# A change to a kernel

A Trainium2 kernel in Tile for eight cores. Each change is traced through the code before it is run; then its result is given, and at the end why.

## The inputs

From the reference program:

~~~python
kernel_name = 'mk_flamingo_gated_d1_seqx_r8_1472a2'
~~~

The reference program's inputs, by name, type and shape, before any split over the cores:

~~~text
x: bfloat16 [4, 256, 256]
ctx_2048: bfloat16 [4, 1601, 256]
g_xattn: bfloat16 [1]
g_ffn: bfloat16 [1]
L0_xattn_Wq: bfloat16 [256, 256]
L0_xattn_bq: bfloat16 [256]
L0_xattn_Wkv: bfloat16 [256, 512]
L0_xattn_bkv: bfloat16 [512]
L0_xattn_Wp: bfloat16 [256, 256]
L0_xattn_bp: bfloat16 [256]
L0_ffn_router_w: bfloat16 [64, 256]
L0_ffn_gate_up_proj: bfloat16 [64, 128, 256]
L0_ffn_down_proj: bfloat16 [64, 256, 64]
L0_ffn_shared_gate_w: bfloat16 [64, 256]
L0_ffn_shared_up_w: bfloat16 [64, 256]
L0_ffn_shared_down_w: bfloat16 [256, 64]
L0_ffn_shared_expert_gate_w: bfloat16 [1, 256]
~~~

## The kernel

This version passes the check below. Parts that the changes do not touch are left out, as marked.

~~~python
import math
import concourse.bass as bass
import concourse.tile as tile
from concourse import mybir
f32 = mybir.dt.float32
bf16 = mybir.dt.bfloat16
f16 = mybir.dt.float16
ALU = mybir.AluOpType
ACT = mybir.ActivationFunctionType
AX = mybir.AxisListType
PSUM = bass.MemoryType.PSUM
AXES = ("core_a", "core_b", "hbm")
RG = [list(range(8))]
NK = 6404
NCH = 51
QB = 256
NQB = 4
# ... lines 18 to 23 stand in the diff
        "L0_xattn_bq": (AXES,),
        "L0_ffn_gate_up_proj": (AXES, None, None),
        "L0_ffn_down_proj": (AXES, None, None),
    }
def rg_of(c):
    if c < 48:
        return c % 4, c // 4
    return 0, 12 + (c - 48)
def kernel(tc, ins, outs):
    nc = tc.nc
    out = outs[0]
    x = ins["x"][:, :, :].flatten_outer_dims()
    ctx = ins["ctx_2048"][:, :, :].flatten_outer_dims()
    from contextlib import ExitStack
    with ExitStack() as es:
        cp = es.enter_context(tc.tile_pool(name="const", bufs=1))
        wk = es.enter_context(tc.tile_pool(name="work", bufs=2))
        ep = es.enter_context(tc.tile_pool(name="ep", bufs=3))
        pp = es.enter_context(tc.tile_pool(name="ps", bufs=1, space=PSUM))
        def ps_mx2(shape=(128, 1024), dt=f32):
            return pp.tile(list(shape), dt, tag="mx2", name="mx2")
        def ps_mx1(shape=(128, 512), dt=f32):
            return pp.tile(list(shape), dt, tag="mx1", name="mx1")
        def ps_st2(shape=(128, 1024), dt=f32):
            return pp.tile(list(shape), dt, tag="st2", name="st2")
        def ps_st1(shape=(128, 512), dt=f32):
            return pp.tile(list(shape), dt, tag="st1", name="st1")
        def ps_acc(shape=(128, 512), dt=f32):
            return pp.tile(list(shape), dt, tag="acc", name="acc")
        def ps_misc(shape=(128, 512), dt=f32):
            return pp.tile(list(shape), dt, tag="misc", name="misc")
        pid = nc.sync.partition_id()
        x_nat = cp.tile([128, 8, 256], bf16, name="x_nat")
        nc.sync.dma_start(out=x_nat[:], in_=x.rearrange("(t p) c -> p t c", p=128))
        wq = cp.tile([128, 2, 32], bf16, name="wq")
        nc.scalar.dma_start(out=wq[:], in_=ins["L0_xattn_Wq"][:, :].rearrange("(k p) n -> p k n", p=128))
        wkv = cp.tile([128, 2, 2, 32], bf16, name="wkv")
        wkv_src = ins["L0_xattn_Wkv"][:, :].rearrange("(k p) n -> p k n", p=128)
        nc.sync.dma_start(out=wkv[:, :, 0, :], in_=wkv_src[:, :, bass.ds(pid * 32, 32)])
        nc.sync.dma_start(out=wkv[:, :, 1, :], in_=wkv_src[:, :, bass.ds(pid * 32 + 256, 32)])
        bias_kv = cp.tile([1, 2, 32], bf16, name="bias_kv")
        bkv_src = ins["L0_xattn_bkv"][:].unsqueeze(0)
        nc.sync.dma_start(out=bias_kv[:, 0, :], in_=bkv_src[:, bass.ds(pid * 32, 32)])
        nc.sync.dma_start(out=bias_kv[:, 1, :], in_=bkv_src[:, bass.ds(pid * 32 + 256, 32)])
        bias_q = cp.tile([1, 32], bf16, name="bias_q")
        nc.scalar.dma_start(out=bias_q[:], in_=ins["L0_xattn_bq"][:].unsqueeze(0))
        cxs = []
        ctx_main = ctx[0:6400, :].rearrange("(p c) f -> p c f", p=128)
        for b in range(7):
            lo, hi = b * 8, min(b * 8 + 8, 50)
            cxp = wk.tile([128, 8, 256], bf16, name="cxp", bufs=4)
            nc.sync.dma_start(out=cxp[:, 0:hi - lo, :], in_=ctx_main[:, lo:hi, :])
            cxs.append(cxp)
        cx4 = cp.tile([128, 256], bf16, name="cx4")
        nc.gpsimd.memset(cx4[:], 0.0)
        nc.sync.dma_start(out=cx4[0:4, :], in_=ctx[6400:6404, :])
        gts = cp.tile([128, 2, 1], bf16, name="gts")
        nc.scalar.dma_start(out=gts[:, 0, :], in_=ins["g_xattn"][:].unsqueeze(0).partition_broadcast(128) if False else ins["g_xattn"][:].unsqueeze(0).to_broadcast([128, 1]))
        nc.scalar.dma_start(out=gts[:, 1, :], in_=ins["g_ffn"][:].unsqueeze(0).to_broadcast([128, 1]))
        wp = cp.tile([32, 8, 256], bf16, name="wp")
# ... lines 84 to 91 stand in the diff
            for e in range(2):
                for gu in range(2):
                    nc.scalar.dma_start(out=gun[e * 64:(e + 1) * 64, gu, p, :], in_=gu_src[2 * p + e, gu * 64:(gu + 1) * 64, :])
        dn = cp.tile([128, 2, 8, 64], bf16, name="dn")
        for k in range(2):
            nc.scalar.dma_start(out=dn[:, k], in_=ins["L0_ffn_down_proj"][:, k * 128:(k + 1) * 128, :].rearrange("e p i -> p e i"))
        rwn = cp.tile([65, 256], bf16, name="rwn")
        nc.scalar.dma_start(out=rwn[0:64, :], in_=ins["L0_ffn_router_w"][:, :])
        nc.scalar.dma_start(out=rwn[64:65, :], in_=ins["L0_ffn_shared_expert_gate_w"][:, :])
        sgun = cp.tile([128, 256], bf16, name="sgun")
        nc.scalar.dma_start(out=sgun[0:64, :], in_=ins["L0_ffn_shared_gate_w"][:, :])
        nc.scalar.dma_start(out=sgun[64:128, :], in_=ins["L0_ffn_shared_up_w"][:, :])
        sdn = cp.tile([128, 2, 64], bf16, name="sdn")
        nc.scalar.dma_start(out=sdn[:], in_=ins["L0_ffn_shared_down_w"][:, :].rearrange("(k p) i -> p k i", p=128))
        identf = cp.tile([128, 128], f32, name="identf")
        nc.gpsimd.memset(identf[:], 1.0)
        nc.gpsimd.affine_select(out=identf[:], in_=identf[:], compare_op=ALU.is_equal, fill=0.0, base=0, pattern=[[-1, 128]], channel_multiplier=1)
        identb = cp.tile([128, 128], bf16, name="identb")
        nc.gpsimd.tensor_copy(identb[:], identf[:])
        identh = cp.tile([128, 128], f16, name="identh")
        nc.gpsimd.tensor_copy(identh[:], identf[:])
        onesb = cp.tile([128, 128], bf16, name="onesb")
        nc.gpsimd.memset(onesb[:], 1.0)
        onesh = cp.tile([128, 32], f16, name="onesh")
        nc.gpsimd.memset(onesh[:], 1.0)
        ones4 = cp.tile([1, 128], bf16, name="ones4")
        nc.gpsimd.memset(ones4[:], 0.0)
        nc.gpsimd.memset(ones4[:, 0:4], 1.0)
        sel = cp.tile([128, 2, 32], f32, name="sel")
        nc.gpsimd.memset(sel[:], 0.0)
        for h in range(2):
            for j in range(4):
                nc.gpsimd.tensor_copy(sel[32 * j:32 * j + 32, h, 16 * h:16 * h + 16], identf[32 * j:32 * j + 32, 32 * j + 16 * h:32 * j + 16 * h + 16])
        esel = cp.tile([64, 4096], bf16, name="esel")
        nc.gpsimd.memset(esel[:], 1.0)
        nc.gpsimd.affine_select(out=esel[:], in_=esel[:], compare_op=ALU.is_ge, fill=0.0, base=0, pattern=[[1, 4096]], channel_multiplier=-64)
        nc.gpsimd.affine_select(out=esel[:], in_=esel[:], compare_op=ALU.is_ge, fill=0.0, base=63, pattern=[[-1, 4096]], channel_multiplier=64)
        c1024 = cp.tile([128, 1], f16, name="c1024")
        nc.gpsimd.memset(c1024[:], 1024.0)
        c127 = cp.tile([128, 1], f32, name="c127")
        nc.gpsimd.memset(c127[:], -0.5)
        tg = cp.tile([128, 2], f32, name="tg")
        nc.scalar.activation(tg[:].unsqueeze(2), gts[:], ACT.Tanh)
        xT = cp.tile([128, 8, 2, 128], bf16, name="xT")
        for g in range(2):
            pt = ps_st2((128, 1024), bf16)
            for t4 in range(4):
                for k in range(2):
                    nc.tensor.transpose(pt[:, (t4 * 2 + k) * 128:(t4 * 2 + k + 1) * 128], x_nat[:, g * 4 + t4, k * 128:(k + 1) * 128], identb[:])
            nc.scalar.copy(xT[:, g * 4:(g + 1) * 4, :, :].rearrange("p t k n -> p (t k n)"), pt[:])
        st6 = cp.tile([128, 8, 6], f32, name="st6")
        mv = cp.tile([128, 8, 2], f32, name="mv")
        for t in range(8):
            nc.vector.bn_stats(st6[:, t, :], x_nat[:, t, :])
        for t in range(8):
            nc.vector.bn_aggr(mv[:, t, :], st6[:, t, :])
        ve = cp.tile([128, 8], f32, name="ve")
        nc.vector.tensor_scalar(out=ve[:], in0=mv[:, :, 1], scalar1=1e-5, scalar2=None, op0=ALU.add)
        rstd = cp.tile([128, 8], f32, name="rstd")
        nc.gpsimd.tensor_tensor(out=rstd[:], in0=ve[:], in1=c127[:].to_broadcast([128, 8]), op=ALU.pow)
        rs4 = cp.tile([128, 8], f32, name="rs4")
        nc.vector.tensor_scalar(out=rs4[:], in0=rstd[:], scalar1=0.25, scalar2=None, op0=ALU.mult)
        pq = ps_acc((128, 512))
        for t in range(8):
            for k in range(2):
                nc.tensor.matmul(pq[:, t * 32:(t + 1) * 32], lhsT=xT[:, t, k, :], rhs=wq[:, k, :], start=(k == 0), stop=(k == 1))
        for k in range(2):
            nc.tensor.matmul(pq[:, 256:288], lhsT=onesb[:], rhs=wq[:, k, :], start=(k == 0), stop=(k == 1))
        nc.tensor.matmul(pq[:, 288:320], lhsT=onesb[0:1, :], rhs=bias_q[:], start=True, stop=True)
        cb = cp.tile([128, 64], f32, name="cb")
        nc.scalar.copy(cb[:], pq[:, 256:320])
        q0 = wk.tile([128, 8, 32], f32, name="q0")
        nc.vector.tensor_tensor(out=q0[:], in0=cb[:, 0:32].unsqueeze(1).to_broadcast([128, 8, 32]), in1=mv[:, :, 0:1].to_broadcast([128, 8, 32]), op=ALU.mult)
        nc.vector.tensor_tensor(out=q0[:], in0=pq[:, 0:256].rearrange("p (t n) -> p t n", t=8), in1=q0[:], op=ALU.subtract)
        nc.vector.tensor_tensor(out=q0[:], in0=q0[:], in1=rs4[:].unsqueeze(2).to_broadcast([128, 8, 32]), op=ALU.mult)
        nc.vector.scalar_tensor_tensor(out=q0[:], in0=cb[:, 32:64].unsqueeze(1).to_broadcast([128, 8, 32]), scalar=0.25, in1=q0[:], op0=ALU.mult, op1=ALU.add)
        def quant(dst, src, dims, tagp):
            sh = [128] + dims
            mxv = wk.tile(sh, f32, name=tagp + "m")
            nc.vector.tensor_reduce(out=mxv[:], in_=src, axis=AX.X, op=ALU.max, apply_absolute_value=True)
            sc = wk.tile(sh, f32, name=tagp + "s")
            nc.vector.tensor_scalar(out=sc[:], in0=mxv[:], scalar1=1.0 / 127.0, scalar2=1e-8, op0=ALU.mult, op1=ALU.max)
            rc = wk.tile(sh, f32, name=tagp + "r")
            nc.vector.reciprocal(rc[:], sc[:])
            t1 = wk.tile(sh + [16], f32, name=tagp + "t")
            nc.vector.tensor_tensor(out=t1[:], in0=src, in1=rc[:].unsqueeze(len(sh)).to_broadcast(sh + [16]), op=ALU.mult)
            nc.vector.tensor_scalar(out=t1[:], in0=t1[:], scalar1=MAGIC, scalar2=-MAGIC, op0=ALU.add, op1=ALU.add)
            nc.vector.tensor_scalar(out=t1[:], in0=t1[:], scalar1=-127.0, scalar2=127.0, op0=ALU.max, op1=ALU.min)
            nc.vector.tensor_tensor(out=dst, in0=t1[:], in1=sc[:].unsqueeze(len(sh)).to_broadcast(sh + [16]), op=ALU.mult)
        qaug = cp.tile([128, 8, 2, 4, 32], f16, name="qaug")
        nc.gpsimd.memset(qaug[:], 0.0)
        nc.gpsimd.memset(qaug[:, :, :, :, 18:19], 1.0)
        quant(qaug[:].rearrange("p t h r c -> p (t h) r c")[:, :, 0, 0:16], q0[:].rearrange("p t (h d) -> p (t h) d", h=2), [16], "qq")
        for r in range(1, 4):
            nc.gpsimd.tensor_copy(qaug[:].rearrange("p t h r c -> p (t h) r c")[:, :, r, 0:16], qaug[:].rearrange("p t h r c -> p (t h) r c")[:, :, 0, 0:16])
        QT1 = [cp.tile([128, 1024], f16, name=f"QT1_{h}") for h in range(2)]
        QT2 = [cp.tile([128, 1024], f16, name=f"QT2_{h}") for h in range(2)]
        def qtranspose(dst, pst, t, h):
            nc.tensor.transpose(pst, qaug[:, t, h, :, :].rearrange("p r c -> p (r c)"), identh[:])
        for h in range(2):
            pt = ps_st2((128, 1024), f16)
            for t in range(8):
                qtranspose(None, pt[:, t * 128:(t + 1) * 128], t, h)
            nc.scalar.copy(QT1[h][:], pt[:])
        kaug = cp.tile([128, 2, NCH, 32], f16, name="kaug")
# ... lines 197 to 201 left out
        KT = [cp.tile([128, 1920], f16, name=f"KT{h}") for h in range(2)]
        for b in range(7):
            c0, c1 = b * 8, min(b * 8 + 8, NCH)
            nb = c1 - c0
            pkv = ps_mx1((128, 8, 2, 32))
            cxT = wk.tile([128, 8, 2, 128], bf16, name="cxT")
            for g0 in range(0, nb, 4):
                g1 = min(g0 + 4, nb)
                pt = ps_st2((128, 4, 2, 128), bf16)
                for c in range(g0, g1):
                    cc = c0 + c
                    src = cxs[cc // 8][:, cc % 8, :] if cc < 50 else cx4[:]
                    for k in range(2):
                        nc.tensor.transpose(pt[:, c - g0, k, :], src[:, k * 128:(k + 1) * 128], identb[:])
                if (g0 // 4) % 2 == 0:
                    nc.scalar.copy(cxT[:, g0:g1], pt[:, 0:g1 - g0])
                else:
                    nc.vector.tensor_copy(cxT[:, g0:g1], pt[:, 0:g1 - g0])
            for c in range(nb):
                bl = ones4 if c0 + c == 50 else onesb
                nc.tensor.matmul(pkv[:, c], lhsT=bl[0:1, :], rhs=bias_kv[:], start=True, stop=False)
                for k in range(2):
                    nc.tensor.matmul(pkv[:, c], lhsT=cxT[:, c, k, :], rhs=wkv[:, k], start=False, stop=(k == 1))
            nc.scalar.copy(vraw[:, c0:c1, :], pkv[:, 0:nb, 1, :])
            kf = wk.tile([128, 2, 8, 16], f32, name="kf")
            nc.scalar.copy(kf[:, :, 0:nb, :], pkv[:, 0:nb, 0, :].rearrange("p c (h d) -> p h c d", h=2))
            quant(kaug[:, :, c0:c1, 0:16], kf[:, :, 0:nb, :], [2, nb], f"kq{nb}")
        for h in range(2):
            for g in range(2):
                pt = ps_st1((128, 6, 128), f16)
                for i in range(6):
                    c = (g * 6 + i) * 4
                    nc.tensor.transpose(pt[:, i, :], kaug[:, h, c:c + 4, :].rearrange("p c n -> p (c n)"), identh[:])
                nc.scalar.copy(KT[h][:, g * 768:(g + 1) * 768], pt[:].rearrange("p i n -> p (i n)"))
            pt = ps_st1((32, 3, 128), f16)
            for i in range(3):
                nc.tensor.transpose(pt[:, i, :], kaug[:, h, 48 + i, :], identh[:])
            nc.scalar.copy(KT[h][0:32, 1536:1920], pt[:].rearrange("p i n -> p (i n)"))
        vm = cp.tile([128, 32], f32, name="vm")
        nc.vector.tensor_reduce(out=vm[:], in_=vraw[:].rearrange("p c n -> p n c"), axis=AX.X, op=ALU.max, apply_absolute_value=True)
        pv = ps_misc((128, 512))
        nc.tensor.transpose(pv[0:32, 0:128], vm[:], identf[:])
        vmx = cp.tile([32, 1], f32, name="vmx")
        nc.vector.tensor_reduce(out=vmx[:], in_=pv[0:32, 0:128], axis=AX.X, op=ALU.max)
        sv = cp.tile([32, 1], f32, name="sv")
        nc.vector.tensor_scalar(out=sv[:], in0=vmx[:], scalar1=1.0 / 127.0, scalar2=1e-8, op0=ALU.mult, op1=ALU.max)
        rv = cp.tile([32, 1], f32, name="rv")
        nc.vector.reciprocal(rv[:], sv[:])
        rvb = cp.tile([32, 128], f32, name="rvb")
        nc.vector.tensor_scalar(out=rvb[:], in0=identf[0:32, :], scalar1=0.0, scalar2=rv[:], op0=ALU.mult, op1=ALU.add)
        nc.tensor.matmul(pv[:, 128:160], lhsT=rvb[:], rhs=identf[0:32, 0:32], start=True, stop=True)
        rvv = cp.tile([128, 32], f32, name="rvv")
        nc.vector.tensor_copy(rvv[:], pv[:, 128:160])
        nc.gpsimd.tensor_tensor(out=vraw[:], in0=vraw[:], in1=rvv[:].unsqueeze(1).to_broadcast([128, NCH, 32]), op=ALU.mult)
        nc.vector.tensor_scalar(out=vraw[:], in0=vraw[:], scalar1=MAGIC, scalar2=-MAGIC, op0=ALU.add, op1=ALU.add)
        vi = cp.tile([128, NCH, 32], f16, name="vi")
        nc.vector.tensor_scalar(out=vi[:], in0=vraw[:], scalar1=-127.0, scalar2=127.0, op0=ALU.max, op1=ALU.min)
        for c in range(NCH):
            nc.tensor.matmul(pv[0:32, 160:161], lhsT=vi[:, c, :], rhs=c1024[:], start=(c == 0), stop=(c == NCH - 1))
        corr = cp.tile([32, 1], f32, name="corr")
        nc.vector.tensor_copy(corr[:], pv[0:32, 160:161])
        wsend = cp.tile([128, 3072], bf16, name="wsend")
        wall = cp.tile([128, 8, 3072], bf16, name="wall")
        for gu in range(2):
            pt = ps_st2((128, 2, 4, 128), bf16)
            for k in range(2):
                for p in range(4):
                    nc.tensor.transpose(pt[:, k, p, :], gun[:, gu, p, k * 128:(k + 1) * 128], identb[:])
            nc.scalar.copy(wsend[:, gu * 1024:(gu + 1) * 1024], pt[:].rearrange("p k q n -> p (k q n)"))
        pt = ps_st2((128, 4, 2, 128), bf16)
        for p in range(4):
            for k in range(2):
                nc.tensor.transpose(pt[:, p, k, :], dn[:, k, 2 * p:2 * p + 2, :].rearrange("p e i -> p (e i)"), identb[:])
        nc.scalar.copy(wsend[:, 2048:3072], pt[:].rearrange("p q k n -> p (q k n)"))
        with tc.collective(replica_groups=RG, shared_outs=[wall[:]], sems=1) as cc:
            inc = cc.remote_dma_broadcast_einops(wall[:], wsend[:], remote_sem=cc.sems[0], repeat="R p f -> S p R f")
            cc.wait_inc(cc.sems[0], inc, acquire=[wall[:]])
        rwT = cp.tile([128, 2, 65], f32, name="rwT")
        sgT = cp.tile([128, 2, 128], bf16, name="sgT")
        sdT = cp.tile([64, 256], bf16, name="sdT")
        pt = ps_misc((128, 1024), bf16)
        for k in range(2):
            nc.tensor.transpose(pt[:, k * 66:k * 66 + 65], rwn[:, k * 128:(k + 1) * 128], identb[0:65, 0:65])
            nc.tensor.transpose(pt[:, 256 + k * 128:256 + (k + 1) * 128], sgun[:, k * 128:(k + 1) * 128], identb[:])
            nc.tensor.transpose(pt[0:64, 512 + k * 128:512 + (k + 1) * 128], sdn[:, k, :], identb[:])
# ... lines 287 to 471 stand in the diff
~~~

## The check

Each version is built for the chip and then run in the instruction-level simulator with its race detector on. The run must end, and the outputs must be finite and agree with the reference within bounds. A version can fail by a data race, a semaphore race, a deadlock, NaN or inf, wrong values, a read of memory that it has not written, or a refusal by the build. The simulator fills memory that was never written with NaN and refuses most reads of bytes that still belong to an earlier tile. Tile gives a tile its slot at its first write; tiles of one tag take their slots in the order in which the code first writes them, while other ready work may be reordered; a deadlock over slots is found when the kernel is built.

## Change 1, to the kernel above

~~~diff
--- before.py
+++ after.py
@@ -18,6 +18,7 @@
 MAGIC = 12582912.0
 LN255 = math.log(255.0)
 PAD = -30000.0
+TAILS = [(0, 96), (768, 32)]
 def input_shard_spec():
     return {
         "L0_xattn_Wq": (None, AXES),
@@ -84,8 +85,11 @@
         nc.scalar.dma_start(out=wp[:], in_=ins["L0_xattn_Wp"][:, :].rearrange("(r p) f -> p r f", p=32))
         bp = cp.tile([1, 256], bf16, name="bp")
         nc.scalar.dma_start(out=bp[:], in_=ins["L0_xattn_bp"][:].unsqueeze(0))
-        xmine = cp.tile([128, 256], bf16, name="xmine")
-        nc.sync.dma_start(out=xmine[:], in_=x[bass.ds(pid * 128, 128), :])
+        xmine = []
+        for gi, (tok0, n) in enumerate(TAILS):
+            xm = cp.tile([n, 256], bf16, name=f"xmine{gi}")
+            nc.sync.dma_start(out=xm[:], in_=x[bass.ds(pid * n + tok0, n), :])
+            xmine.append(xm)
         gu_src = ins["L0_ffn_gate_up_proj"][:, :, :]
         gun = cp.tile([128, 2, 4, 256], bf16, name="gun")
         for p in range(4):
@@ -287,185 +291,275 @@
         nc.scalar.copy(rwT[:], pt[:, 0:132].rearrange("p (k n) -> p k n", k=2)[:, :, 0:65])
         nc.scalar.copy(sgT[:].rearrange("p k n -> p (k n)"), pt[:, 256:512])
         nc.scalar.copy(sdT[:], pt[0:64, 512:768])
-        pay = cp.tile([32, 1024], bf16, name="pay")
+        pay = [cp.tile([32, 8 * n], bf16, name=f"pay{gi}") for gi, (_, n) in enumerate(TAILS)]
         pmax = cp.tile([128, 2, 8, 9], f32, name="pmax")
         nm = cp.tile([128, 2, 8], f32, name="nm")
-        def pass1(qb, h):
+        units = [(qb, h) for qb in range(NQB) for h in range(2)]
+        def p1_steps(qb, h):
+            steps = []
+            lt = lambda j, t: QT1[h][32 * j:32 * j + 16, t * 128:(t + 1) * 128]
+            kt = lambda j, a, b: KT[h][32 * j:32 * j + 16, a:b]
             for t in (2 * qb, 2 * qb + 1):
-                lt = lambda j: QT1[h][32 * j:32 * j + 16, t * 128:(t + 1) * 128]
-                kt = lambda j, a, b: KT[h][32 * j:32 * j + 16, a:b]
                 for g in range(4):
-                    two = ps_mx2()
-                    one = ps_mx1()
-                    for s in range(3):
-                        b = 3 * g + s
-                        j, blk = b % 4, b // 4
-                        dst = two[:, s * 512:(s + 1) * 512] if s < 2 else one[:]
-                        nc.tensor.matmul(dst, lhsT=lt(j), rhs=kt(j, blk * 512, (blk + 1) * 512), start=True, stop=True)
-                    nc.vector.tensor_reduce(out=pmax[:, h, t, 2 * g:2 * g + 1], in_=two[:], axis=AX.X, op=ALU.max)
-                    nc.vector.tensor_reduce(out=pmax[:, h, t, 2 * g + 1:2 * g + 2], in_=one[:], axis=AX.X, op=ALU.max)
+                    st = {}
+                    def f2(t=t, g=g, st=st):
+                        st["two"] = two = ps_mx2()
+                        for q in range(2):
+                            b = 3 * g + q
+                            j, blk = (b + 2) % 4, b // 4
+                            nc.tensor.matmul(two[:, q * 512:(q + 1) * 512], lhsT=lt(j, t), rhs=kt(j, blk * 512, (blk + 1) * 512), start=True, stop=True)
+                        nc.vector.tensor_reduce(out=pmax[:, h, t, 2 * g:2 * g + 1], in_=two[:], axis=AX.X, op=ALU.max)
+                    def f1(t=t, g=g, st=st):
+                        one = ps_mx1()
+                        b = 3 * g + 2
+                        j, blk = (b + 2) % 4, b // 4
+                        nc.tensor.matmul(one[:], lhsT=lt(j, t), rhs=kt(j, blk * 512, (blk + 1) * 512), start=True, stop=True)
+                        nc.vector.tensor_reduce(out=pmax[:, h, t, 2 * g + 1:2 * g + 2], in_=one[:], axis=AX.X, op=ALU.max)
+                    steps.append((f2, f1))
+            def r2():
+                t = 2 * qb
+                two = ps_mx2()
+                nc.tensor.matmul(two[:, 0:260], lhsT=lt(0, t), rhs=kt(0, 1536, 1796), start=True, stop=True)
+                nc.vector.tensor_reduce(out=pmax[:, h, t, 8:9], in_=two[:, 0:260], axis=AX.X, op=ALU.max)
+            def r1():
+                t = 2 * qb + 1
                 one = ps_mx1()
-                nc.tensor.matmul(one[:, 0:260], lhsT=lt(0), rhs=kt(0, 1536, 1796), start=True, stop=True)
+                nc.tensor.matmul(one[:, 0:260], lhsT=lt(0, t), rhs=kt(0, 1536, 1796), start=True, stop=True)
                 nc.vector.tensor_reduce(out=pmax[:, h, t, 8:9], in_=one[:, 0:260], axis=AX.X, op=ALU.max)
-            ts = slice(2 * qb, 2 * qb + 2)
-            nc.vector.tensor_reduce(out=nm[:, h, ts], in_=pmax[:, h, ts, :], axis=AX.X, op=ALU.max, negate=True)
-            nb4 = nm[:, h, ts].unsqueeze(2).to_broadcast([128, 2, 4])
-            nc.vector.tensor_scalar(out=qaug[:, ts, h, :, 16], in0=nb4, scalar1=LN255, scalar2=None, op0=ALU.add)
-            nc.vector.scalar_tensor_tensor(out=qaug[:, ts, h, :, 17], in0=nb4, scalar=LN255, in1=qaug[:, ts, h, :, 16], op0=ALU.add, op1=ALU.subtract)
+                ts = slice(2 * qb, 2 * qb + 2)
+                nc.vector.tensor_reduce(out=nm[:, h, ts], in_=pmax[:, h, ts, :], axis=AX.X, op=ALU.max, negate=True)
+                nb4 = nm[:, h, ts].unsqueeze(2).to_broadcast([128, 2, 4])
+                nc.vector.tensor_scalar(out=qaug[:, ts, h, :, 16], in0=nb4, scalar1=LN255, scalar2=None, op0=ALU.add)
+                nc.vector.scalar_tensor_tensor(out=qaug[:, ts, h, :, 17], in0=nb4, scalar=LN255, in1=qaug[:, ts, h, :, 16], op0=ALU.add, op1=ALU.subtract)
+            steps.append((r2, r1))
+            return steps
+        def qt2(qb, h):
             pt = ps_misc((128, 256), f16)
             for t2 in range(2):
                 qtranspose(None, pt[:, t2 * 128:(t2 + 1) * 128], 2 * qb + t2, h)
             nc.vector.tensor_copy(QT2[h][:, qb * QB:(qb + 1) * QB], pt[:])
         pairs = [((j, 2 * b), (j, 2 * b + 1)) for b in range(6) for j in range(4)]
+        groups = [pairs[3 * g:3 * g + 3] for g in range(8)] + [[((0, 12), (0, 13)), ((0, 14),)]]
         accS = {}
-        def pass2(qb, h):
-            acc = ps_acc()
-            cnt = [0]
-            def kmm(lhsT, rhs, col):
-                cj = cnt[0] % 4
-                nc.tensor.matmul(acc[32 * cj:32 * cj + lhsT.shape[1], col:col + 256], lhsT=lhsT, rhs=rhs, start=(cnt[0] < 4), stop=True, skip_group_check=True)
-                cnt[0] += 1
+        ust = {}
+        def st_fill(u, g, part):
+            qb, h = units[u]
             qs = slice(qb * QB, (qb + 1) * QB)
-            for g in range(9):
-                two, one = ps_st2(), ps_st1()
-                if g < 8:
-                    grp = pairs[3 * g:3 * g + 3]
-                else:
-                    grp = [((0, 12), (0, 13)), ((0, 14),)]
-                chunks = []
-                for s, pr in enumerate(grp):
-                    for e, (j, i) in enumerate(pr):
-                        dst = (two[:, s * 512 + e * 256:s * 512 + (e + 1) * 256] if s < 2 else one[:, e * 256:(e + 1) * 256])
-                        nc.tensor.matmul(dst, lhsT=KT[h][32 * j:32 * j + 32, i * 128:(i + 1) * 128], rhs=QT2[h][32 * j:32 * j + 32, qs], start=True, stop=True)
-                        chunks.append(4 * i + j if i < 12 else 36 + i)
-                n = len(chunks) * 256
-                E = ep.tile([128, 1536], f16, name="E")
-                R = ep.tile([128, 1536], f16, name="R")
-                n2 = min(n, 1024)
-                nc.scalar.activation(E[:, 0:n2], two[:, 0:n2], ACT.Exp)
-                if n > 1024:
-                    nc.scalar.activation(E[:, 1024:n], one[:, 0:n - 1024], ACT.Exp)
-                nc.gpsimd.tensor_scalar(out=R[:, 0:n], in0=E[:, 0:n], scalar1=1.0, scalar2=1024.0, op0=ALU.mult, op1=ALU.add)
-                for s, c in enumerate(chunks):
-                    kmm(onesh[:], E[:, s * 256:(s + 1) * 256], 256)
-                for s, c in enumerate(chunks):
-                    kmm(vi[:, c, :], R[:, s * 256:(s + 1) * 256], 0)
-            a = wk.tile([128, 512], f32, name=f"accS{h}", bufs=1)
-            nc.scalar.copy(a[:], acc[:])
-            accS[h] = a
+            grp = groups[g]
+            d = ust.setdefault((u, g), {})
+            if part == 0:
+                d["E"] = ep.tile([128, 1536], f16, name="E")
+                d["chunks"] = [4 * i + j if i < 12 else 36 + i for pr in grp for (j, i) in pr]
+            dst = ps_st2() if part == 0 else ps_st1()
+            sub = grp[0:2] if part == 0 else grp[2:3]
+            if g == 8:
+                sub = grp[0:1] if part == 0 else grp[1:2]
+            n = 0
+            for pr in sub:
+                for (j, i) in pr:
+                    nc.tensor.matmul(dst[:, n:n + 256], lhsT=KT[h][32 * j:32 * j + 32, i * 128:(i + 1) * 128], rhs=QT2[h][32 * j:32 * j + 32, qs], start=True, stop=True)
+                    n += 256
+            off = 0 if part == 0 else (1024 if g < 8 else 512)
+            nc.scalar.activation(d["E"][:, off:off + n], dst[:, 0:n], ACT.Exp)
+            if part == 1:
+                nn = off + n
+                d["R"] = ep.tile([128, 1536], f16, name="R")
+                nc.gpsimd.tensor_scalar(out=d["R"][:, 0:nn], in0=d["E"][:, 0:nn], scalar1=1.0, scalar2=1024.0, op0=ALU.mult, op1=ALU.add)
+        def accmm(u, g, which):
+            if u not in accS:
+                accS[u] = [ps_acc(), 0]
+            acc = accS[u][0]
+            d = ust[(u, g)]
+            src = d["E"] if which == 0 else d["R"]
+            for q, c in enumerate(d["chunks"]):
+                cj = accS[u][1] % 4
+                col = 256 if which == 0 else 0
+                nc.tensor.matmul(acc[32 * cj:32 * cj + 32, col:col + 256], lhsT=onesh[:] if which == 0 else vi[:, c, :], rhs=src[:, q * 256:(q + 1) * 256], start=(accS[u][1] < 4), stop=True, skip_group_check=True)
+                accS[u][1] += 1
+        def acc_out(u):
+            a = wk.tile([128, 512], f32, name=f"accS{units[u][1]}", bufs=1)
+            nc.scalar.copy(a[:], accS[u][0][:])
+            accS[u].append(a)
         def finish(qb):
-            po = ps_misc((128, 512))
+            po = ps_misc() if qb < 3 else ps_st1()
             for h in range(2):
-                nc.tensor.matmul(po[0:32, :], lhsT=sel[:, h, :], rhs=accS[h][:], start=(h == 0), stop=(h == 1))
+                nc.tensor.matmul(po[0:32, :], lhsT=sel[:, h, :], rhs=accS[2 * qb + h][2][:], start=(h == 0), stop=(h == 1))
             r = wk.tile([32, 256], f32, name="fr")
             nc.vector.reciprocal(r[:], po[0:32, 256:512])
             nc.vector.tensor_scalar(out=r[:], in0=r[:], scalar1=1e-8, scalar2=sv[:], op0=ALU.max, op1=ALU.mult)
-            nc.vector.scalar_tensor_tensor(out=pay[:, qb * QB:(qb + 1) * QB], in0=po[0:32, 0:256], scalar=corr[:], in1=r[:], op0=ALU.subtract, op1=ALU.mult)
-        units = [(qb, h) for qb in range(NQB) for h in range(2)]
-        pass1(*units[0])
-        for u, (qb, h) in enumerate(units):
-            if u + 1 < len(units):
-                pass1(*units[u + 1])
-            pass2(qb, h)
-            if h == 1:
-                finish(qb)
-        NT = 128
-        orecv = cp.tile([32, 8, NT], bf16, name="orecv")
-        with tc.collective(replica_groups=RG, shared_outs=[orecv[:]], sems=1) as cc:
-            inc = cc.remote_dma_broadcast_einops(orecv[:], pay[:], remote_sem=cc.sems[0], rearrange="R p (S t) -> S p R t")
-            cc.wait_inc(cc.sems[0], inc, acquire=[orecv[:]])
-        po = ps_acc()
-        nc.tensor.matmul(po[0:NT, 0:256], lhsT=onesb[0:1, 0:NT], rhs=bp[:], start=True, stop=False)
-        for r in range(8):
-            nc.tensor.matmul(po[0:NT, 0:256], lhsT=orecv[:, r, :], rhs=wp[:, r, :], start=False, stop=(r == 7))
-        x1 = cp.tile([NT, 256], f32, name="x1")
-        nc.vector.scalar_tensor_tensor(out=x1[:], in0=po[0:NT, 0:256], scalar=tg[0:NT, 0:1], in1=xmine[:], op0=ALU.mult, op1=ALU.add)
-        s6 = cp.tile([NT, 6], f32, name="s6")
-        nc.vector.bn_stats(s6[:], x1[:])
-        m2 = cp.tile([NT, 2], f32, name="m2")
-        nc.vector.bn_aggr(m2[:], s6[:])
-        v2 = cp.tile([NT, 1], f32, name="v2")
-        nc.vector.tensor_scalar(out=v2[:], in0=m2[:, 1:2], scalar1=1e-5, scalar2=None, op0=ALU.add)
-        r2 = cp.tile([NT, 1], f32, name="r2")
-        nc.gpsimd.tensor_tensor(out=r2[:], in0=v2[:], in1=c127[0:NT, :], op=ALU.pow)
-        hh = cp.tile([NT, 256], f32, name="hh")
-        nc.vector.tensor_scalar(out=hh[:], in0=x1[:], scalar1=m2[:, 0:1], scalar2=r2[:], op0=ALU.subtract, op1=ALU.mult)
-        ph = ps_misc((128, 512))
-        for k in range(2):
-            nc.tensor.transpose(ph[:, k * NT:(k + 1) * NT], hh[:, k * 128:(k + 1) * 128], identf[0:NT, 0:NT])
-        hT = cp.tile([128, 2, NT], f32, name="hT")
-        hTb = cp.tile([128, 2, NT], bf16, name="hTb")
-        nc.scalar.copy(hT[:].rearrange("p k n -> p (k n)"), ph[:, 0:2 * NT])
-        nc.vector.tensor_copy(hTb[:].rearrange("p k n -> p (k n)"), ph[:, 0:2 * NT])
-        pl = ps_acc()
-        for k in range(2):
-            nc.tensor.matmul(pl[0:NT, 0:65], lhsT=hT[:, k, :], rhs=rwT[:, k, :], start=(k == 0), stop=(k == 1))
-        lg = cp.tile([NT, 65], f32, name="lg")
-        nc.vector.tensor_copy(lg[:], pl[0:NT, 0:65])
-        t8 = cp.tile([NT, 8], f32, name="t8")
-        nc.vector.max(t8[:], lg[:, 0:64])
-        lr = cp.tile([NT, 64], f32, name="lr")
-        nc.vector.match_replace(lr[:], t8[:], lg[:, 0:64], -1e30)
-        nmx = cp.tile([NT, 1], f32, name="nmx")
-        nc.vector.tensor_scalar(out=nmx[:], in0=t8[:, 0:1], scalar1=-1.0, scalar2=None, op0=ALU.mult)
-        ea = cp.tile([NT, 64], f32, name="ea")
-        eb = cp.tile([NT, 64], f32, name="eb")
-        nc.scalar.activation(ea[:], lg[:, 0:64], ACT.Exp, bias=nmx[:])
-        nc.scalar.activation(eb[:], lr[:], ACT.Exp, bias=nmx[:])
-        sg = cp.tile([NT, 1], f32, name="sg")
-        nc.scalar.activation(sg[:], lg[:, 64:65], ACT.Tanh, scale=0.5)
-        cm = cp.tile([NT, 64], f32, name="cm")
-        cs = cp.tile([NT, 1], f32, name="cs")
-        nc.vector.scalar_tensor_tensor(out=cm[:], in0=ea[:], scalar=1.0, in1=eb[:], op0=ALU.mult, op1=ALU.subtract, accum_out=cs[:])
-        nc.vector.reciprocal(cs[:], cs[:])
-        hg = cp.tile([NT, 1], f32, name="hg")
-        nc.vector.tensor_scalar(out=hg[:], in0=tg[0:NT, 1:2], scalar1=0.5, scalar2=None, op0=ALU.mult)
-        cw = cp.tile([NT, 65], f32, name="cw")
-        nc.vector.tensor_scalar(out=cw[:, 0:64], in0=cm[:], scalar1=cs[:], scalar2=hg[:], op0=ALU.mult, op1=ALU.mult)
-        nc.vector.tensor_scalar(out=sg[:], in0=sg[:], scalar1=0.5, scalar2=0.5, op0=ALU.mult, op1=ALU.add)
-        nc.vector.tensor_tensor(out=sg[:], in0=sg[:], in1=hg[:], op=ALU.mult)
-        pc = ps_misc((128, 512))
-        nc.tensor.transpose(pc[0:64, 0:NT], cw[:, 0:64], identf[0:NT, 0:NT])
-        cT = cp.tile([64, NT], bf16, name="cT")
-        nc.vector.tensor_copy(cT[:], pc[0:64, 0:NT])
-        yb = ps_acc((128, 512))
-        y = yb[0:NT, 0:256]
-        actb = cp.tile([128, 32, NT], bf16, name="actb")
-        PG = 4
-        for g in range(32 // PG):
-            pg, pu, pc2 = ps_mx2((128, 2, PG * NT)), None, ps_st1((128, PG, NT))
-            for q in range(PG):
-                p = g * PG + q
-                r, pl4 = p // 4, p % 4
-                for gu in range(2):
-                    for k in range(2):
-                        w0 = gu * 1024 + k * 512 + pl4 * 128
-                        nc.tensor.matmul(pg[:, gu, q * NT:(q + 1) * NT], lhsT=wall[:, r, w0:w0 + 128], rhs=hTb[:, k, :], start=(k == 0), stop=(k == 1))
-                nc.tensor.matmul(pc2[:, q, :], lhsT=esel[:, p * 128:(p + 1) * 128], rhs=cT[:], start=True, stop=True)
-            th = wk.tile([128, PG * NT], f32, name="th", bufs=1)
-            nc.scalar.activation(th[:], pg[:, 0, :], ACT.Tanh, scale=0.5)
-            nc.vector.scalar_tensor_tensor(out=th[:], in0=th[:], scalar=1.0, in1=pg[:, 0, :], op0=ALU.add, op1=ALU.mult)
-            nc.vector.tensor_tensor(out=th[:], in0=th[:], in1=pg[:, 1, :], op=ALU.mult)
-            nc.vector.tensor_tensor(out=actb[:, g * PG:(g + 1) * PG, :].rearrange("p q n -> p (q n)"), in0=th[:], in1=pc2[:].rearrange("p q n -> p (q n)"), op=ALU.mult)
-        for p in range(32):
-            r, pl4 = p // 4, p % 4
-            nc.tensor.matmul(y, lhsT=actb[:, p, :], rhs=wall[:, r, 2048 + pl4 * 256:2048 + (pl4 + 1) * 256], start=(p == 0), stop=(p == 31))
-        pgs = ps_st2((128, 1024))
-        for gu in range(2):
+            gi = 0 if qb < 3 else 1
+            c0 = qb * QB - TAILS[gi][0]
+            nc.vector.scalar_tensor_tensor(out=pay[gi][:, c0:c0 + QB], in0=po[0:32, 0:256], scalar=corr[:], in1=r[:], op0=ALU.subtract, op1=ALU.mult)
+        def tail(gi):
+            tok0, NT = TAILS[gi]
+            tt = lambda shape, dt, name: cp.tile(shape, dt, name=f"{name}_{gi}")
+            orecv = tt([32, 8, NT], bf16, "orecv")
+            with tc.collective(replica_groups=RG, shared_outs=[orecv[:]], sems=1) as cc:
+                inc = cc.remote_dma_broadcast_einops(orecv[:], pay[gi][:], remote_sem=cc.sems[0], rearrange="R p (S t) -> S p R t")
+                cc.wait_inc(cc.sems[0], inc, acquire=[orecv[:]])
+            yield 3
+            po = ps_misc()
+            nc.tensor.matmul(po[0:NT, 0:256], lhsT=onesb[0:1, 0:NT], rhs=bp[:], start=True, stop=False)
+            for r in range(8):
+                nc.tensor.matmul(po[0:NT, 0:256], lhsT=orecv[:, r, :], rhs=wp[:, r, :], start=False, stop=(r == 7))
+            x1 = tt([NT, 256], f32, "x1")
+            nc.vector.scalar_tensor_tensor(out=x1[:], in0=po[0:NT, 0:256], scalar=tg[0:NT, 0:1], in1=xmine[gi][:], op0=ALU.mult, op1=ALU.add)
+            s6 = tt([NT, 6], f32, "s6")
+            nc.vector.bn_stats(s6[:], x1[:])
+            m2 = tt([NT, 2], f32, "m2")
+            nc.vector.bn_aggr(m2[:], s6[:])
+            v2 = tt([NT, 1], f32, "v2")
+            nc.vector.tensor_scalar(out=v2[:], in0=m2[:, 1:2], scalar1=1e-5, scalar2=None, op0=ALU.add)
+            r2 = tt([NT, 1], f32, "r2")
+            nc.gpsimd.tensor_tensor(out=r2[:], in0=v2[:], in1=c127[0:NT, :], op=ALU.pow)
+            yield 2
+            hh = tt([NT, 256], f32, "hh")
+            nc.vector.tensor_scalar(out=hh[:], in0=x1[:], scalar1=m2[:, 0:1], scalar2=r2[:], op0=ALU.subtract, op1=ALU.mult)
+            ph = ps_misc((128, 512))
             for k in range(2):
-                nc.tensor.matmul(pgs[0:64, gu * 512:gu * 512 + NT], lhsT=sgT[:, k, gu * 64:(gu + 1) * 64], rhs=hTb[:, k, :], start=(k == 0), stop=(k == 1))
-        ths = cp.tile([64, NT], f32, name="ths")
-        nc.scalar.activation(ths[:], pgs[0:64, 0:NT], ACT.Tanh, scale=0.5)
-        nc.vector.scalar_tensor_tensor(out=ths[:], in0=ths[:], scalar=1.0, in1=pgs[0:64, 0:NT], op0=ALU.add, op1=ALU.mult)
-        acts = cp.tile([64, NT], bf16, name="acts")
-        nc.vector.tensor_tensor(out=acts[:], in0=ths[:], in1=pgs[0:64, 512:512 + NT], op=ALU.mult)
-        pys = ps_mx1()
-        nc.tensor.matmul(pys[0:NT, 0:256], lhsT=acts[:], rhs=sdT[:], start=True, stop=True)
-        nc.vector.scalar_tensor_tensor(out=x1[:], in0=pys[0:NT, 0:256], scalar=sg[:], in1=x1[:], op0=ALU.mult, op1=ALU.add)
-        yo = cp.tile([NT, 256], bf16, name="yo")
-        nc.vector.tensor_tensor(out=yo[:], in0=y, in1=x1[:], op=ALU.add)
-        every = wk.tile([NT, 8, 256], bf16, tag="cxp", name="every", bufs=4)
-        with tc.collective(replica_groups=RG, shared_outs=[every[:]], sems=1) as cc:
-            inc = cc.remote_dma_broadcast_einops(every[:], yo[:], remote_sem=cc.sems[0], repeat="R p f -> S p R f")
-            cc.wait_inc(cc.sems[0], inc, acquire=[every[:]])
-        nc.sync.dma_start(out=out[:, :, :].flatten_outer_dims().rearrange("(r p) f -> p r f", p=128), in_=every[:])
+                nc.tensor.transpose(ph[:, k * NT:(k + 1) * NT], hh[:, k * 128:(k + 1) * 128], identf[0:NT, 0:NT])
+            hT = tt([128, 2, NT], f32, "hT")
+            hTb = tt([128, 2, NT], bf16, "hTb")
+            nc.vector.tensor_copy(hTb[:].rearrange("p k n -> p (k n)"), ph[:, 0:2 * NT])
+            nc.vector.tensor_copy(hT[:].rearrange("p k n -> p (k n)"), ph[:, 0:2 * NT])
+            yield 1
+            pl = ps_misc()
+            for k in range(2):
+                nc.tensor.matmul(pl[0:NT, 0:65], lhsT=hT[:, k, :], rhs=rwT[:, k, :], start=(k == 0), stop=(k == 1))
+            lg = tt([NT, 65], f32, "lg")
+            nc.vector.tensor_copy(lg[:], pl[0:NT, 0:65])
+            t8 = tt([NT, 8], f32, "t8")
+            nc.vector.max(t8[:], lg[:, 0:64])
+            lr = tt([NT, 64], f32, "lr")
+            nc.vector.match_replace(lr[:], t8[:], lg[:, 0:64], -1e30)
+            nmx = tt([NT, 1], f32, "nmx")
+            nc.vector.tensor_scalar(out=nmx[:], in0=t8[:, 0:1], scalar1=-1.0, scalar2=None, op0=ALU.mult)
+            ea = tt([NT, 64], f32, "ea")
+            eb = tt([NT, 64], f32, "eb")
+            nc.scalar.activation(ea[:], lg[:, 0:64], ACT.Exp, bias=nmx[:])
+            nc.scalar.activation(eb[:], lr[:], ACT.Exp, bias=nmx[:])
+            sg = tt([NT, 1], f32, "sg")
+            nc.scalar.activation(sg[:], lg[:, 64:65], ACT.Tanh, scale=0.5)
+            cm = tt([NT, 64], f32, "cm")
+            cs = tt([NT, 1], f32, "cs")
+            nc.vector.scalar_tensor_tensor(out=cm[:], in0=ea[:], scalar=1.0, in1=eb[:], op0=ALU.mult, op1=ALU.subtract, accum_out=cs[:])
+            nc.vector.reciprocal(cs[:], cs[:])
+            cw = tt([NT, 64], f32, "cw")
+            nc.vector.tensor_scalar(out=cw[:], in0=cm[:], scalar1=cs[:], scalar2=hg[0:NT, :], op0=ALU.mult, op1=ALU.mult)
+            nc.vector.tensor_scalar(out=sg[:], in0=sg[:], scalar1=0.5, scalar2=0.5, op0=ALU.mult, op1=ALU.add)
+            nc.vector.tensor_tensor(out=sg[:], in0=sg[:], in1=hg[0:NT, :], op=ALU.mult)
+            yield 1
+            pc = ps_misc((128, 512))
+            nc.tensor.transpose(pc[0:64, 0:NT], cw[:], identf[0:NT, 0:NT])
+            cT = tt([64, NT], bf16, "cT")
+            nc.vector.tensor_copy(cT[:], pc[0:64, 0:NT])
+            pgs = ps_mx2((128, 1024))
+            for gu in range(2):
+                for k in range(2):
+                    nc.tensor.matmul(pgs[0:64, gu * 512:gu * 512 + NT], lhsT=sgT[:, k, gu * 64:(gu + 1) * 64], rhs=hTb[:, k, :], start=(k == 0), stop=(k == 1))
+            ths = tt([64, NT], f32, "ths")
+            nc.scalar.activation(ths[:], pgs[0:64, 0:NT], ACT.Tanh, scale=0.5)
+            nc.vector.scalar_tensor_tensor(out=ths[:], in0=ths[:], scalar=1.0, in1=pgs[0:64, 0:NT], op0=ALU.add, op1=ALU.mult)
+            acts = tt([64, NT], bf16, "acts")
+            nc.vector.tensor_tensor(out=acts[:], in0=ths[:], in1=pgs[0:64, 512:512 + NT], op=ALU.mult)
+            yield 1
+            pys = ps_mx1()
+            nc.tensor.matmul(pys[0:NT, 0:256], lhsT=acts[:], rhs=sdT[:], start=True, stop=True)
+            nc.vector.scalar_tensor_tensor(out=x1[:], in0=pys[0:NT, 0:256], scalar=sg[:], in1=x1[:], op0=ALU.mult, op1=ALU.add)
+            yb = ps_misc((128, 512))
+            y = yb[0:NT, 0:256]
+            PG = min(512 // NT, 16)
+            actb = tt([128, 32, NT], bf16, "actb")
+            prev = None
+            def down(p0, p1):
+                for p in range(p0, p1):
+                    r, pl4 = p // 4, p % 4
+                    nc.tensor.matmul(y, lhsT=actb[:, p, :], rhs=wall[:, r, 2048 + pl4 * 256:2048 + (pl4 + 1) * 256], start=(p == 0), stop=(p == 31))
+            for p0 in range(0, 32, PG):
+                np_ = min(PG, 32 - p0)
+                pg, pc2 = ps_mx2((128, 2, 512)), ps_mx1((128, 512))
+                for q in range(np_):
+                    p = p0 + q
+                    r, pl4 = p // 4, p % 4
+                    for gu in range(2):
+                        for k in range(2):
+                            w0 = gu * 1024 + k * 512 + pl4 * 128
+                            nc.tensor.matmul(pg[:, gu, q * NT:(q + 1) * NT], lhsT=wall[:, r, w0:w0 + 128], rhs=hTb[:, k, :], start=(k == 0), stop=(k == 1))
+                    nc.tensor.matmul(pc2[:, q * NT:(q + 1) * NT], lhsT=esel[:, p * 128:(p + 1) * 128], rhs=cT[:], start=True, stop=True)
+                w = np_ * NT
+                th = wk.tile([128, 512], f32, name="th", bufs=1)
+                nc.scalar.activation(th[:, 0:w], pg[:, 0, 0:w], ACT.Tanh, scale=0.5)
+                nc.vector.scalar_tensor_tensor(out=th[:, 0:w], in0=th[:, 0:w], scalar=1.0, in1=pg[:, 0, 0:w], op0=ALU.add, op1=ALU.mult)
+                nc.vector.tensor_tensor(out=th[:, 0:w], in0=th[:, 0:w], in1=pg[:, 1, 0:w], op=ALU.mult)
+                nc.vector.tensor_tensor(out=actb[:, p0:p0 + np_, :].rearrange("p q n -> p (q n)"), in0=th[:, 0:w], in1=pc2[:, 0:w], op=ALU.mult)
+                yield 1
+                if prev is not None:
+                    down(*prev)
+                prev = (p0, p0 + np_)
+            down(*prev)
+            yo = tt([NT, 256], bf16, "yo")
+            nc.vector.tensor_tensor(out=yo[:], in0=y, in1=x1[:], op=ALU.add)
+            yield 1
+            every = wk.tile([NT, 8, 256], bf16, tag="cxp", name=f"every{gi}", bufs=4)
+            with tc.collective(replica_groups=RG, shared_outs=[every[:]], sems=1) as cc:
+                inc = cc.remote_dma_broadcast_einops(every[:], yo[:], remote_sem=cc.sems[0], repeat="R p f -> S p R f")
+                cc.wait_inc(cc.sems[0], inc, acquire=[every[:]])
+            nc.sync.dma_start(out=out[:, :, :].flatten_outer_dims()[tok0:tok0 + 8 * NT, :].rearrange("(r p) f -> p r f", p=NT), in_=every[:])
+        hg = cp.tile([128, 1], f32, name="hg")
+        nc.vector.tensor_scalar(out=hg[:], in0=tg[:, 1:2], scalar1=0.5, scalar2=None, op0=ALU.mult)
+        ET = mybir.EngineType
+        with tc.manual_schedule(engines={ET.PE, ET.Activation, ET.DVE, ET.Pool}):
+            p1 = []
+            for u, (qb, h) in enumerate(units):
+                sts = p1_steps(qb, h)
+                for k, stp in enumerate(sts):
+                    p1.append((stp, u if k == len(sts) - 1 else None))
+            LEAD = 9 + 2
+            pend = []
+            def run_p1(i, part):
+                if i < len(p1):
+                    p1[i][0][part]()
+                    if part == 1 and p1[i][1] is not None:
+                        pend.append(p1[i][1])
+            for i in range(LEAD):
+                run_p1(i, 0)
+                run_p1(i, 1)
+                if pend and i >= 9:
+                    qt2(*units[pend.pop(0)])
+            steps = [(u, g) for u in range(8) for g in range(9)]
+            g0 = None
+            wait = 0
+            for s in range(len(steps) + 3):
+                if s < len(steps):
+                    u, g = steps[s]
+                    if pend:
+                        qt2(*units[pend.pop(0)])
+                    st_fill(u, g, 0)
+                    run_p1(s + LEAD, 0)
+                if 0 <= s - 3 < len(steps):
+                    u3, g3 = steps[s - 3]
+                    accmm(u3, g3, 1)
+                    if g3 == 8:
+                        acc_out(u3)
+                        if u3 % 2 == 1:
+                            finish(u3 // 2)
+                            if u3 // 2 == 2:
+                                g0 = tail(0)
+                                wait = 2
+                if 0 <= s - 2 < len(steps):
+                    accmm(*steps[s - 2], 0)
+                if s < len(steps):
+                    st_fill(u, g, 1)
+                    run_p1(s + LEAD, 1)
+                if g0 is not None and s + LEAD >= len(p1):
+                    wait -= 1
+                    if wait <= 0:
+                        try:
+                            wait = next(g0)
+                        except StopIteration:
+                            g0 = None
+            if g0 is not None:
+                for _ in g0:
+                    pass
+            for _ in tail(1):
+                pass
~~~

### Trace

**Step 1. Hunks in order.**
- Hunk 1 adds `TAILS = [(0, 96), (768, 32)]`.
- Hunk 2 replaces `xmine` [128,256] by `xmine0` [96,256] and `xmine1` [32,256].
- Hunk 3 splits `pay` into [32,768] and [32,256].
- `pass1` becomes `p1_steps` with halves on tags `mx2` and `mx1`, and `j = (b + 2) % 4`. `qt2` is split out on tag `misc`.
- `pass2` becomes `st_fill` (`st2`, `st1`, E, R), `accmm` (`acc`) and `acc_out`. `finish` uses `misc`, or `st1` for qb 3.
- The tail becomes a generator run for two token groups, with its own const tiles and three collectives' worth of tiles. `cw` shrinks to 64 columns and `hg` becomes shared.
- A software pipeline issues everything under `manual_schedule` for PE, ACT, DVE and Pool.

**Step 2. Token maps.** Core pid reads `x[bass.ds(pid * n + tok0, n), :]`: group 0 covers 0..767 (last start 672), group 1 768..1023 (last start 992). `finish` uses `c0 = qb * QB - TAILS[gi][0]`: 0, 256, 512 into `pay[0]`, then 0 into `pay[1]`. The split `(S t)` gives t = 96 and 32, so core S receives exactly its `xmine` tokens. The output slice `tok0:tok0 + 8 * NT` with `(r p)` and p = NT is the same map. Every row is written once per core.

**Step 3. First pass.** b = 3g+q runs 0..11, blk = b//4, and j is a rotation inside each block, so all 12 (j, blk) pairs occur. The two matmuls of `f2` use different row tiles but separate banks; `f1` has the one bank of `mx1`. The next fill of either bank follows its `tensor_reduce`. Remainders: `r2` writes column 8 for t = 2qb, `r1` for 2qb+1. `nm` is formed in `r1`, after all nine columns of both t are written.

**Step 4. When does each QT2 block arrive?** `p1` has 8×9 = 72 entries and LEAD is 11. Entry 8 appends unit 0; at i = 9 `qt2` runs. Entry 17 runs at s = 6, `qt2` for unit 1 at s = 7, first use at s = 9. Last: entry 71 at s = 60, `qt2` for unit 7 at s = 61, first use at s = 63. Every block is written before `st_fill` reads it. Distinct units take distinct columns or h.

**Step 5. E and R slots (three each).** E(s) is first written in `st_fill(s, 0)` and last read by `accmm(s, 0)` at s+2 (Pool read it at s). E(s+3) starts at s+3, after that. R(s) is written at the end of s and read by `accmm(s, 1)` at s+3; R(s+3) is written later in that same step by `st_fill(u, g, 1)`. Both orders put the release before the new write, so no slot cycle arises.
Chunk offsets: groups 0–7 fill 1024 then 512 columns; group 8 fills 512 then 256 at `off` 512, nn = 768 and three chunks. Only written columns are read.

**Step 6. Accumulator.** For unit u, E of g = 0 comes at step s0+2 and R at s0+3. The first four E matmuls, one per quadrant, carry `start=True`. The Trainium skill on PSUM says such a matmul clears the bits over the bank in the quadrants written; columns 0..255 therefore are clear and the first R matmul there overwrites. Six chunks in group 0 mean the later R matmuls all have `start=False`. Nothing restarts mid-group. Unit change at step s: `accmm(u,8,1)`, `acc_out(u)`, then `accmm` of (u+1,0) takes a new `acc`. The ACT copy precedes the new first write.
`accS0` and `accS1` have one buffer each. Unit 2 is copied out after `finish(0)` at unit 1's end. Closed.

**Step 7. Does the generator hold a PSUM slot another user needs?** `finish(2)` is at s = 56 and makes the generator. It advances only once s+11 ≥ 72, so from s = 61: wait 1, then s = 62 starts the collective, s = 65 `po`, s = 67 `ph`, s = 68 `pl`, s = 69 `pc` and `pgs`, s = 70 `pys` and the first expert group. The first `down` on `yb` follows at s = 71. Could `qt2` or `finish` want `misc` while `yb` lives? The last `qt2` was at s = 61, and `finish(3)` at s = 74 takes `po = ps_misc() if qb < 3 else ps_st1()`, i.e. `st1`, whose fills ended at s = 71. `mx2` and `mx1` lost their other users at s = 60. `tail(1)` starts only after `yb` has been read by `yo`.

**Step 8. Tail interior.** NT = 96: PG = 5, 480 columns, seven groups (last 2). NT = 32: PG = 16, two groups. All stay within 512 columns. The (q, gu) groups in `pg` finish their k loop before the next start in that bank; clearing bits of finished columns leaves data. `down` covers 0..31 across `prev`, with start at 0 and stop at 31, after `actb` is written. `th` has one slot and its readers precede the next group. Each DVE operation has at most one PSUM tensor input. ACT reads `pg` before DVE does, through `th`, so no bank is shared at once; `hT` and `hTb` are both DVE copies. `hg[0:NT, :]` is written before the first `next`.

**Step 9. Legality.** Outputs start at partition 0 with 96, 64 or 32 rows. `cw[:]` is [NT,64], transposed with `identf[0:NT, 0:NT]`. Pool touches only `E`, `R`, `v2`, `r2`: SBUF. PSUM tags sum to 2+1+2+1+1+1 = 8 banks, unchanged.

**Step 10. SBUF bytes per partition, rounded to 32.** Const before the tail: up to `cx4` 5184; through `sdn` 18272; through `esel` 28320; through `cb` 33120; `qaug`, QT1, QT2 45408; `kaug` 51936; `vraw`, whose definition is in the omitted lines, as f32 58464; KT 66144; through `corr` 70304; `wsend` and `wall` 125600; through `sdT` 127168; `pay`, `pmax`, `nm`, `hg` 129888. Tail tiles: `orecv` 2048, `x1` 2048, four stats 256, `hh` 2048, `hT`+`hTb` 1536, router set 3392, `cT` 256, `ths`+`acts` 768, `actb` 8192, `yo` 1024, giving 151456. Work: `q0` 2048, `qq` 2432, `cxp` 16384, `cxT` 8192, `kf` 2048, `kq8` 2432, `kq3` 960, `accS` 4096, `fr` 2048, `th` 2048, giving 194144. E and R 18432 give 212576. The SBUF figures, 224 − 16 KiB, make about 208 KiB. It fits by only a few hundred bytes, provided the omitted lines hold no further tile and the builder reserves little more.

**Step 11. Collectives.** Each core issues the same three kinds in the same order: `orecv0`, `every0`, `orecv1`, `every1`. If a wait sits on Pool at s = 62, `pay[0]` was complete at s = 56 in code order, so every core can send without passing its own wait; later R work is only delayed. `every` takes `cxp` slots whose context readers ended long before. No cross-core cycle appears.

**Step 12. Weighing.** No wrong index, stale read or slot cycle was found. The tightest items are the space total and `yb` held in `misc` across yields; the latter is closed by `po = ps_misc() if qb < 3 else ps_st1()`. The forecast is a pass, with a refusal for space as the main residual risk.

Verdict before the run: it passes the check (chance of passing: 77 in 100).

### Result

The version passed the check.

## Why change 1 passed

A near version deadlocked:

~~~text
concourse.bass_interp.DeadlockException: Deadlock detected!
Tile acc_1313 (needed by I-1314, InstMatmult from kernel.py::377) is waiting for a slot of tag 'acc' (without tag= or offset=, a tile's tag is its name) of pool 'ps' (bufs=1); all of that tag's slots are held by acc_1030.
If the tiles on a line above must be live at the same time, raise bufs= for their tag or give some of them another tag.
Core 0, ins I-1315, InstMatmult from kernel.py::377 deadlocked waiting for instruction I-1314, InstMatmult from kernel.py::377 to start in instruction I-1315
[cut]
~~~

From that version to this one:

~~~diff
--- before.py
+++ after.py
@@ -382,5 +382,5 @@
             accS[u].append(a)
         def finish(qb):
-            po = ps_misc((128, 512))
+            po = ps_misc() if qb < 3 else ps_st1()
             for h in range(2):
                 nc.tensor.matmul(po[0:32, :], lhsT=sel[:, h, :], rhs=accS[2 * qb + h][2][:], start=(h == 0), stop=(h == 1))
@@ -537,6 +537,4 @@
                     st_fill(u, g, 0)
                     run_p1(s + LEAD, 0)
-                if 0 <= s - 2 < len(steps):
-                    accmm(*steps[s - 2], 0)
                 if 0 <= s - 3 < len(steps):
                     u3, g3 = steps[s - 3]
@@ -549,4 +547,6 @@
                                 g0 = tail(0)
                                 wait = 2
+                if 0 <= s - 2 < len(steps):
+                    accmm(*steps[s - 2], 0)
                 if s < len(steps):
                     st_fill(u, g, 1)
~~~

The weak place is the unit change. `acc` has a single slot (the pool has `bufs=1`), and `accmm` asks for a new tile when `u not in accS`. At s = 11, `steps[s - 2]` is (1, 0) and `steps[s - 3]` is (0, 8), so one step both opens unit 1's tile and finishes unit 0's.

The passing order is `accmm(u3, g3, 1)`, then `acc_out(u3)`, then `accmm(*steps[s - 2], 0)`. The last R matmuls and the copy to `accS0` therefore come before the new tile's first write.

In the near version the last call stood first. Its message says that acc_1313, needed by matmul I-1314, waits for a slot of tag 'acc' held by acc_1030. The holder's remaining matmuls and its `nc.scalar.copy` were written after I-1314. I-1315 waits for I-1314 to start, which fits PE keeping code order inside `tc.manual_schedule`. That acc_1030 is unit 0's tile is likely; the message does not name the unit.

That tag 'acc' has one slot, held by acc_1030, comes from the message; that a slot is freed only after its tile's last access is Tile's rule; the order comes from the code. Moving the call below `acc_out` removes the cycle. The deadlock was found while building, so nothing reached a chip.

The trace in hindsight. The forecast was right. Step 6's "The ACT copy precedes the new first write" is the order the near version lacked.

Step 1, "three collectives' worth of tiles", is false: each `tail` call has two, four in all.

Step 7, "The first `down` on `yb` follows at s = 71", is false: `prev` is still None there, so it comes at s = 72.

Step 9, "Outputs start at partition 0 with 96, 64 or 32 rows", is false: `acc` starts at `32 * cj` and `pg` has 128 rows. "Pool touches only" omits `c127`.

Step 10 recounts to 212576, but rests on left-out lines for `vraw`. Step 11, "the same three kinds", is false: the four collectives that it lists are of two kinds, `orecv` and `every`. Its Pool wait was a guess: by default `wait_inc` executes nothing. The pass settles the open doubt about space.

To carry over. When a software pipeline under a manual schedule crosses from one accumulator tile to the next on a one-slot tag, list the calls of that single step in code order. Check that the old tile's last write and its copy-out stand before the new tile's first write.
